# A change to a kernel

A Trainium2 kernel in raw Bass. Each change is traced through the code before it is run; then its result is given, and at the end why.

## The inputs

From the reference program:

~~~python
kernel_name = 'mk_prb_d2_jaxref_r8_09b2d6'
~~~

The reference program's inputs, by name, type and shape:

~~~text
L0_attn_x: float32 [8, 512, 128]
L0_attn_norm_w: float32 [128]
L0_attn_Wq: float32 [128, 128]
L0_attn_Wk: float32 [128, 128]
L0_attn_Wv: float32 [128, 128]
L0_attn_Wqf: float32 [8, 16]
L0_attn_Wkf: float32 [8, 16]
L0_attn_Wout: float32 [256, 128]
L0_ffn_w1_w: float32 [512, 128]
L0_ffn_w1_s: float32 [512]
L0_ffn_w2_w: float32 [512, 128]
L0_ffn_w2_s: float32 [512]
L0_ffn_h1_w: float32 [512, 512]
L0_ffn_h1_s: float32 [512]
L0_ffn_h2_w: float32 [512, 512]
L0_ffn_h2_s: float32 [512]
L0_ffn_w3_w: float32 [128, 512]
L0_ffn_w3_s: float32 [128]
L1_attn_Wq: float32 [128, 128]
L1_attn_bq: float32 [128]
L1_attn_Wk: float32 [128, 128]
L1_attn_bk: float32 [128]
L1_attn_Wv: float32 [128, 128]
L1_attn_bv: float32 [128]
L1_attn_Wo: float32 [128, 128]
L1_attn_bo: float32 [128]
L1_attn_ln_gamma: float32 [128]
L1_attn_ln_beta: float32 [128]
L1_ffn_Wg: float32 [8, 128]
L1_ffn_W1: float32 [8, 128, 512]
L1_ffn_b1: float32 [8, 512]
L1_ffn_W2: float32 [8, 512, 128]
L1_ffn_b2: float32 [8, 128]
~~~

## The kernel

This version passes the check below. Parts that the changes do not touch are left out, as marked.

~~~python
from contextlib import ExitStack
import math
import concourse.bass as bass
from concourse import mybir
F32 = mybir.dt.float32
F32R = mybir.dt.float32r
BF16 = mybir.dt.bfloat16
I32 = mybir.dt.int32
U32 = mybir.dt.uint32
ALU = mybir.AluOpType
ACT = mybir.ActivationFunctionType
AX_X = mybir.AxisListType.X
P = 128
NB, T = 8, 512
FIRST, LAST = 0, NB - 1
NT = T // P
H, D = 16, 8
G, HG = 4, 4
ROWS = 32
FC = 4
E = 8
WIN = 64
WQ = P + WIN
LIN, CAUSAL, SLIDE = range(3)
# ... lines 25 to 32 left out
SLIDE_N = {j: min(WQ, T - P * j) for j in range(NT)}
SLOTS = 4
LOW = 2 * NT * WQ
SENT, PLACED = 3 * 16, HG * 16
SETUP_LOADS, FIRST_LOADS, LATER_LOADS, EXPERT_LOADS = 5, 10, 21, 2
ROUTING = 6
K2 = 2
ROW = P + 2
STRIDE = NB * T + P
TILES = NB * T // P + E - 1
AFTER = E * STRIDE
REGION = AFTER + P * E
NOWHERE = 1 << 16
XB, OB, WB = 8, 4, 4
def tri_units(tag):
    return [f"{tag}{u}" for p in range(H // 2) for u in (f"{2 * p}a", f"{2 * p}b", f"{2 * p + 1}a", f"{2 * p + 1}b", f"_{p}")]
def slide_units(tag):
    return [f"{tag}{h}{u}" for h in range(H) for u in "ab"]
GROUP = 10
PAIRS = G * GROUP
LIN_UNITS, CMAX_UNITS, CAUSAL_UNITS = tri_units("lin"), tri_units("cmax"), tri_units("causal")
SMAX_UNITS, SLIDE_UNITS = slide_units("smax"), slide_units("slide")
HALF = PAIRS // 2
AHEAD, LEAD = 12, 8
def maxima(before):
    sliding = [("smax", n) for n in range(len(SMAX_UNITS))]
    return sliding[:AHEAD] + [("cmax", n) for n in range(PAIRS)] + sliding[AHEAD:] if before else sliding
def scores_by(before, d):
    if not before:
        return 8 + (PAIRS - 8) * d // (len(SMAX_UNITS) - 1)
    return LEAD * d // AHEAD if d < AHEAD else LEAD + 61 * (d + 1 - AHEAD) // 60
def third_at(before):
    return 8 if before else 0
def turned_by(d):
    return {AHEAD + HALF + 2: 0, AHEAD + PAIRS + 2: 1}.get(d)
# ... lines 68 to 73 stand in the diff
        n = a % PAIRS
        if a < PAIRS:
# ... lines 76 to 82 stand in the diff
            a += 1
        units += ["third_layer"] if d == third_at(before) else []
        units += [(SMAX_UNITS if kind == "smax" else CMAX_UNITS)[n]]
        units += ["prefix"] if d == 5 and before else []
        units += ["gatesT"] if (kind, n) == ("cmax", 7) else []
        units += [f"causal_max{turned_by(d)}"] if before and turned_by(d) is not None else []
    while a < 2 * PAIRS:
        units += score(a)
        a += 1
    return units
def slide_order(before, this, after):
    units = []
    for n in range(len(SLIDE_UNITS)):
        units += [SLIDE_UNITS[n]] if this else []
        units += [f"rows{CAUSAL}_2"] if n == 2 and before else []
        units += ["hT1", "xnT1"] if n == 4 and after else []
        units += ["q1", "k1"] if n == 8 and after else []
        units += [f"rows{CAUSAL}_3"] if n == 10 and before else []
        units += ["qm1"] if n == 10 and after else []
        units += [f"cols{CAUSAL}"] if n == 13 and before else []
        units += [f"{which}{c}" for c in range(FC) for which in ("gate", "up")] if n == 14 and after else []
        units += ["mixed_causal"] if n == 18 and before else []
        units += [f"rows{SLIDE}_{SLIDE_TURN[n]}"] if n in SLIDE_TURN and this else []
    return units
def dense_order(this, after):
    units = ["h1_0"] if after else []
    units += [f"rows{SLIDE}_2"] if this else []
    units += ["h1_1", "v1", "h1_2"] if after else []
    units += [f"rows{SLIDE}_3"] if this else []
    units += ["h1_3"] if after else []
    units += [f"cols{SLIDE}"] if this else []
    units += ["h2_0"] if after else []
    units += ["mixed_first"] if this else []
    units += ["h2_1"] if after else []
    units += ["h2_2"] if after else []
# ... lines 118 to 122 left out
def tail_order():
    units, a = ["prefix"], 0
    def score(n):
        return [CAUSAL_UNITS[n]] + ([f"rows{CAUSAL}_{CAUSAL_TURN[n]}"] if n in CAUSAL_TURN else [])
    for n in range(PAIRS):
# ... lines 128 to 131 left out
    for a in range(a, PAIRS):
# ... lines 133 to 137 left out
BANKS = 7
# ... lines 139 to 143 left out
def places_of(units):
    at, done, place = 0, [0] * BANKS, {}
    passed = "h1_1" if "h1_1" in units else f"cols{SLIDE}"
    for unit in units:
        at += -len(units) % BANKS if unit == passed else 0
        place[unit] = at % BANKS, done[at % BANKS]
        done[at % BANKS] += 1
        at += 1
    return place
# ... lines 153 to 172 left out
def build(nc, dram, out):
    with ExitStack() as ctx:
# ... lines 175 to 207 left out
        lg, lgs, ex, exs, gates, rank = (sb(n, [P, NT, E]) for n in ("lg", "lgs", "ex", "exs", "gates", "rank"))
        above, equal = (hrow[:, n:n + 2, :].rearrange("p a (b e) -> p (a b) e", e=E * E) for n in (0, 2))
        m1, gsum, rsum = (sb(n, [P, NT]) for n in ("m1", "gsum", "rsum"))
        gatesT = sb("gatesT_s", [P, T])
        picks, place = sb("picks", [P, NT + 1, K2 * E], BF16), sb("place", [P, NT, K2 * E])
        base, base0 = sb("base", [P, K2 * E]), sb("base0", [P, K2 * E])
        slot, slot_i = sb("slot", [P, NT * K2]), sb("slot_i", [P, NT * K2], U32)
# ... lines 215 to 243 left out
        counts = {
# ... lines 245 to 248 left out
            "divided0": 2 * G, "divided1": G, "divided2": G, "choice_laps": 13,
# ... lines 250 to 254 left out
            "x1_ready": 1, "shifted": 1, "exped": 1, "gated": 1, "picked": 1, "placed": 1, "rows_filled": 2, "gates_filled": 1,
# ... lines 256 to 265 left out
        S = {name: ctx.enter_context(nc.semaphore(name)) for name in counts}
        def due(name, sequence, count):
            (b, ahead), each = sequence, counts[name]
            return b * each + (ahead * each + count)
# ... lines 270 to 277 left out
        def full_sem(run, unit):
            return S[f"full{PLACE[run[0]][unit][0]}"]
        def taken_sem(run, unit):
            return S[f"taken{PLACE[run[0]][unit][0]}"]
        def full_at(run, unit):
            return in_bank(run, unit) + 1
        def taken_at(run, unit):
            return in_bank(run, unit) + 1
        def bank_of(run, unit):
            return bank[PLACE[run[0]][unit][0]]
# ... lines 288 to 302 left out
        def _(sp):
# ... lines 304 to 334 left out
            def split_and_send(run, sequence, name):
# ... lines 336 to 338 left out
                sp.wait_ge(taken_sem(run, name), taken_at(run, name))
# ... lines 340 to 343 left out
            def place_max(run, unit, mrow, to, sem):
                sp.wait_ge(taken_sem(run, unit), taken_at(run, unit))
# ... lines 346 to 353 left out
            def store(run, result_of):
                sp.wait_ge(taken_sem(run, "mixed_causal"), taken_at(run, "mixed_causal"))
# ... lines 356 to 361 left out
            def body(run, before, this, after):
# ... lines 363 to 365 left out
                if this:
                    place_max(run, "slide_max", mrow_s, Q1, "placed_s")
# ... lines 368 to 374 left out
                if after:
                    if this:
                        sp.wait_ge(taken_sem(run, SLIDE_UNITS[-1]), taken_at(run, SLIDE_UNITS[-1]))
# ... lines 378 to 420 left out
        def _(pe):
            def to_bank(run, unit):
                free = in_bank(run, unit)
                if not isinstance(free, int) or free > 0:
                    pe.wait_ge(taken_sem(run, unit), free)
                return bank_of(run, unit)
            def wait_taken(run, unit):
                pe.wait_ge(taken_sem(run, unit), taken_at(run, unit))
            def turn(run, unit, tile, rows=P):
# ... lines 430 to 432 left out
                mm.then_inc(full_sem(run, unit), 1)
            def project(run, unit, w, x):
                pe.matmul(to_bank(run, unit)[:, :], w, x, start=True, stop=True).then_inc(full_sem(run, unit), 1)
            def project_rows(run, unit, x, w, n=P):
# ... lines 437 to 439 left out
                mm.then_inc(full_sem(run, unit), 1)
            def dense(run, unit, w, src, c, parts=range(FC)):
                to = bank_of(run, unit) if parts[0] else to_bank(run, unit)
                for k in parts:
                    mm = pe.matmul(to[:, :], w[:, k, c * P:(c + 1) * P], src[k], start=(k == 0), stop=(k == FC - 1))
                if parts[-1] == FC - 1:
                    mm.then_inc(full_sem(run, unit), 1)
            def scores_into(run, unit, parts):
# ... lines 448 to 450 left out
                mm.then_inc(full_sem(run, unit), 1)
            def q_part(buf, h, a, n):
                return buf[:, h // HG, a:a + n]
            def slide_max(run, n):
# ... lines 455 to 509 left out
            def turn_max(run, unit, mx, last):
                wait_taken(run, last)
                pe.transpose(to_bank(run, unit)[0:mx.shape[1], 0:P], mx, ident[:, :]).then_inc(full_sem(run, unit), 1)
# ... lines 513 to 518 left out
            def mix_causal(run):
# ... lines 520 to 525 left out
                mm.then_inc(full_sem(run, "mixed_causal"), 1)
            def mix_first(run):
# ... lines 528 to 533 left out
                mm.then_inc(full_sem(run, "mixed_first"), 1)
            def third_layer(run):
# ... lines 536 to 539 left out
                        mm = pe.matmul(to[:, t * P:(t + 1) * P], hidden_c[k][:, t * P:(t + 1) * P], w3T[:, k, :], start=(k == 0), stop=(k == FC - 1))
                mm.then_inc(full_sem(run, "third_layer"), 1)
            def prefix(run, now):
                pe.wait_ge(S["picked"], due("picked", now, 1))
                to = to_bank(run, "prefix")
                width = (NT + 1) * K2 * E
                pe.matmul(to[:, 0:width], before_p[:, :], picks[:, :, :].rearrange("p t n -> p (t n)"), start=True, stop=False, skip_group_check=True)
                for t in range(NT):
                    at = (t + 1) * K2 * E
                    mm = pe.matmul(to[:, at:width].rearrange("p (t n) -> p t n", n=K2 * E), ones[:, :],
                                   picks[:, t, :].unsqueeze(1).to_broadcast([P, NT - t, K2 * E]), start=False, stop=t == NT - 1, skip_group_check=True)
                mm.then_inc(full_sem(run, "prefix"), 1)
            def turn_gates(run, sequence):
                pe.wait_ge(S["gated"], due("gated", sequence, 1))
                turn(run, "gatesT", lambda t: gates[:, t, :], rows=E)
            def pairs_stage(run, before):
                _, b = run
                now, previous = (b, 0), (b, -1)
                def linear(n):
                    tri_scores(run, LIN_UNITS, K1, QM, n)
                    if n in LIN_WEIGH:
                        weigh(now, LIN, LIN_WEIGH[n], (SLIDE, previous) if before else None)
                    if n in LIN_TURN:
                        turn_heads(run, now, LIN, LIN_TURN[n])
                def beside_causal(n):
                    if before:
                        causal(run, previous, n)
                    if n == 5:
                        turn_heads(run, now, LIN, 2)
                    if n == 7:
                        weigh(now, LIN, 3)
                    if n == 15:
                        turn_heads(run, now, LIN, 3)
                    if n == 21:
                        turn_attn(run, LIN)
                    if before and n in CAUSAL_WEIGH:
# ... lines 576 to 582 stand in the diff
                a = 0
                for d, (kind, n) in enumerate(maxima(before)):
                    while a < scores_by(before, d):
                        linear(a) if a < PAIRS else beside_causal(a - PAIRS)
                        a += 1
                    if d == third_at(before):
                        if not before:
                            pe.wait_ge(S["w3_scaled"], 1)
                        third_layer(run)
                    if (kind, n) == ("smax", 0):
                        pe.wait_ge(S["slots_q1"], due("slots_q1", now, 16))
                    if (kind, n) == ("cmax", 0):
                        pe.wait_ge(S["slots_k2"], due("slots_k2", previous, PLACED))
                        pe.wait_ge(S["slots_q2"], due("slots_q2", previous, 16))
                    slide_max(run, n) if kind == "smax" else causal_max(run, n)
                    if d == 5 and before:
                        prefix(run, previous)
                    if (kind, n) == ("cmax", 7):
                        turn_gates(run, previous)
                    if before and turned_by(d) is not None:
                        turn_causal_max(run, turned_by(d))
                while a < 2 * PAIRS:
                    beside_causal(a - PAIRS)
                    a += 1
            def slide_stage(run, before, this, after):
                _, b = run
                now, nxt, previous = (b, 0), (b, 1), (b, -1)
                if this:
                    pe.wait_ge(S["placed_s"], due("placed_s", now, PLACED))
                for n in range(len(SLIDE_UNITS)):
                    if this:
                        slide_scores(run, n)
                    if n == 2 and before:
                        turn_heads(run, previous, CAUSAL, 2)
                    if n == 4 and after:
# ... lines 618 to 695 left out
            def tail_stage(run):
                previous = (LAST, 0)
                prefix(run, previous)
# ... lines 699 to 707 left out
                for n in range(PAIRS):
# ... lines 709 to 716 left out
                for a in range(a, PAIRS):
# ... lines 718 to 781 left out
        def _(act):
            def evacuate(run, unit, to, func, scale=1.0, bias=0.0):
                act.wait_ge(full_sem(run, unit), full_at(run, unit))
                return act.activation(to, bank_of(run, unit)[:, :], func, scale=scale, bias=bias)
            def split_hi(run, sequence, name, bias=0.0):
                evacuate(run, name, parts_of[name][0], ACT.Identity, bias=bias).then_inc(S[f"hi_{name}"], 1)
            def probs_from(run, unit, to, func, scale, bias, n=512):
                act.wait_ge(full_sem(run, unit), full_at(run, unit))
                bank = bank_of(run, unit)[:, 0:n]
                if len(to.shape) == 3:
                    bank = bank.rearrange("p (a n) -> p a n", a=2)
                return act.activation(to, bank, func, scale=scale, bias=bias).then_inc(taken_sem(run, unit), 1)
# ... lines 794 to 799 left out
            def tri_unit(run, units, slot, n, func, scale, bias):
                half, u = n % 5 // 2, n % 5
                if u == 4:
                    to = slot.rearrange("p (h n) -> p h n", h=2)[:, :, 1024:PROBS]
                else:
                    to = slot[:, PROBS * half + 512 * (u % 2):PROBS * half + 512 * (u % 2 + 1)]
# ... lines 806 to 809 left out
            def gelu(run, unit, to, scale):
                evacuate(run, unit, to, ACT.Gelu, scale=scale).then_inc(taken_sem(run, unit), 1)
            def linear_stage(run, before):
                now = (run[1], 0)
                for n in range(PAIRS):
# ... lines 815 to 817 left out
                    slot = pair_slot(now, LIN, p) if n % 5 == 0 else slot_of(LIN, p)
                    tri_unit(run, LIN_UNITS, slot, n, ACT.Square, 0.5, 1.0)
# ... lines 820 to 824 left out
            def causal_stage(run, before):
                _, b = run
                now, previous = (b, 0), (b, -1)
                for n in range(PAIRS):
                    if before:
                        slot = pair_slot(previous, CAUSAL, n // 5, (LIN, now)) if n % 5 == 0 else slot_of(CAUSAL, n // 5)
                        tri_unit(run, CAUSAL_UNITS, slot, n, ACT.Exp, SCALE, 0.0)
# ... lines 832 to 835 left out
            def tail_stage(run):
                previous = (LAST, 0)
                for n in range(PAIRS):
                    slot = pair_slot(previous, CAUSAL, n // 5, (SLIDE, previous)) if n % 5 == 0 else slot_of(CAUSAL, n // 5)
                    tri_unit(run, CAUSAL_UNITS, slot, n, ACT.Exp, SCALE, 0.0)
            def slide_stage(run, before, this, after):
# ... lines 842 to 844 left out
                for n in range(len(SLIDE_UNITS)):
                    if this:
                        p, at = n // 4, NT * WQ * (n % 4 // 2) + 2 * WQ * (n % 2)
                        slot = pair_slot(now, SLIDE, p, other) if n % 4 == 0 else slot_of(SLIDE, p)
                        width = WQ + P if n % 2 else 2 * WQ
                        probs_from(run, SLIDE_UNITS[n], slot[:, at:at + width], ACT.Exp, SCALE, 0.0, width)
                    if n == 4 and after:
                        evacuate(run, "hT1", hT[:, :], ACT.Identity, scale=norm_w[:, 0:1]).then_inc(taken_sem(run, "hT1"), 1)
# ... lines 853 to 857 left out
                    if n == 14 and after:
                        for c in range(FC):
                            evacuate(run, f"gate{c}", hidden_a[c], ACT.Silu, scale=s1[:, c:c + 1]).then_inc(taken_sem(run, f"gate{c}"), 1)
            def dense_stage(run, this, after):
# ... lines 862 to 872 left out
                if this:
                    evacuate(run, "hT2", hT[:, :], ACT.Identity, scale=gamma[:, 0:1], bias=beta[:, 0:1]).then_inc(taken_sem(run, "hT2"), 1)
# ... lines 875 to 886 left out
                    act.wait_ge(taken_sem(run, "q2"), taken_at(run, "q2"))
                    act.dma_start(view[2], low.bitcast(F32)).then_inc(S["sent_q2"], 16)
                if after:
# ... lines 890 to 892 left out
                    act.wait_ge(taken_sem(run, "h2_3"), taken_at(run, "h2_3"))
                    act.sem_inc(S["hidden_ready"], 1)
# ... lines 895 to 941 left out
        def _(pool):
            def mask_tri(run, sequence, kind, units, p):
                pair = slot_of(kind, p).rearrange("p (h n) -> p h n", h=2)
                last_unit = units[5 * p + 4]
                pool.wait_ge(taken_sem(run, last_unit), taken_at(run, last_unit))
                for n in range(2):
                    three = pair[:, n, :].rearrange("p (n c) -> p n c", c=256)[:, 0:5:2, 0:P]
                    pool.affine_select(out=three, in_=three, compare_op=ALU.is_ge, fill=0.0, base=0,
                                       pattern=[[0, 3], [1, P]], channel_multiplier=-1)
                last = pair[:, :, TRI_AT[3]:TRI_AT[3] + P]
                pool.affine_select(out=last, in_=last, compare_op=ALU.is_ge, fill=0.0, base=0,
                                   pattern=[[0, 2], [1, P]], channel_multiplier=-1).then_inc(S[f"masked{kind}"], 1)
            def mask_slide(run, p):
                last_unit = SLIDE_UNITS[4 * p + 3]
                pool.wait_ge(taken_sem(run, last_unit), taken_at(run, last_unit))
                tiles = slot_of(SLIDE, p)[:, 0:2 * NT * WQ].rearrange("p (n c) -> p n c", c=WQ)
                near, far = tiles[:, :, 0:WIN], tiles[:, :, P:WQ]
                pool.affine_select(out=near, in_=near, compare_op=ALU.is_ge, fill=0.0, base=0,
                                   pattern=[[0, 2 * NT], [1, WIN]], channel_multiplier=-1)
                pool.affine_select(out=far, in_=far, compare_op=ALU.is_ge, fill=0.0, base=-WIN,
# ... lines 962 to 966 left out
            def add_input(sequence):
                pool.wait_ge(S["xn1"], due("xn1", sequence, 1))
                pool.tensor_tensor(xa[:, :, :], x_in[:, :, :], xn[:, :, :], ALU.add).then_inc(S["xa_ready"], 1)
            def fill_rows(now):
# ... lines 971 to 973 left out
                pool.tensor_copy(rows[:, :, :, 0:P], xn[:, :, :].unsqueeze(2).to_broadcast([P, NT, K2, P])).then_inc(S["rows_filled"], 1)
                pool.tensor_copy(rows[:, :, :, P + 1].bitcast(I32), token[:, :].unsqueeze(2).to_broadcast([P, NT, K2])).then_inc(S["rows_filled"], 1)
                pool.wait_ge(S["rows_filled"], due("rows_filled", now, 2))
                pool.tensor_scalar(token[:, :], token[:, :], float(T), None, ALU.add).then_inc(S["token_laps"], 1)
                pool.wait_ge(S["token_laps"], due("token_laps", now, 1))
            def send_row(now, n):
                if n == 0:
                    pool.wait_ge(S["gates_filled"], due("gates_filled", now, 1))
                    pool.wait_ge(S["placed"], due("placed", now, 1))
                pool.indirect_dma_start(out=sorted_rows, out_offset=bass.IndirectOffsetOnAxis(ap=slot_i[:, n:n + 1], axis=0),
# ... lines 984 to 987 left out
            def add_tile(i):
# ... lines 989 to 994 left out
                pool.indirect_dma_start(out=out.rearrange("b t d -> (b t) d"),
                                        out_offset=bass.IndirectOffsetOnAxis(ap=tile_rows[:, i % XB, P + 1:P + 2].bitcast(U32), axis=0),
                                        in_=tile_out[:, i % OB, :], in_offset=None, bounds_check=NB * T - 1, oob_is_err=False,
                                        compute_op=ALU.add).then_inc(S[f"tile_added{i % OB}"], 16)
            def body(run, before, this, after):
# ... lines 1000 to 1018 left out
                pool.tensor_tensor(y[:, :, :], x1[:, :, :], bo1[:, :].unsqueeze(1).to_broadcast([P, NT, P]), ALU.add)\
                    .then_inc(S["y_init"], 1)
                pool.wait_ge(S["shifted"], due("shifted", now, 1))
                pool.tensor_tensor(ex[:, :, :], euler[:, :, :], lgs[:, :, :], ALU.pow).then_inc(S["exped"], 1)
                fill_rows(now)
            def set_routing():
                pool.iota(counted[:, 0:NT], [[P, NT]], base=0, channel_multiplier=1).then_inc(S["routing_set"], 1)
# ... lines 1026 to 1029 left out
                for k in range(K2):
                    last = pool.iota(counted[:, E * k:E * (k + 1)], [[STRIDE, E]], base=REGION * k, channel_multiplier=0)
# ... lines 1032 to 1034 left out
                pool.tensor_copy(base[:, :], counted[:, 0:K2 * E]).then_inc(S["routing_set"], 1)
                pool.wait_ge(S["routing_set"], 4)
                pool.iota(counted[:, :], [[1, K2 * TILES]], base=0, channel_multiplier=0)
                pool.memset(picks[:, NT, :], 0.0)
# ... lines 1039 to 1042 left out
                pool.affine_select(out=before_p[:, :], in_=ones[:, :], compare_op=ALU.is_gt, fill=0.0, base=0,
# ... lines 1044 to 1062 left out
            pool.tensor_tensor(w3T[:, :, :], w3T[:, :, :], s3.unsqueeze(1).to_broadcast([P, FC, P]), ALU.mult).then_inc(S["w3_scaled"], 1)
# ... lines 1064 to 1078 left out
        def _(dve):
            def lap(name, sequence, n, ins):
                ins.then_inc(S[name], 1)
                dve.wait_ge(S[name], due(name, sequence, n))
            def stats(sequence, nth, src, eps_inner):
                for t in range(NT):
                    last = dve.bn_stats(bn[:, t, :], src[:, t, :])
                lap(f"norm{nth}_laps", sequence, 1, last)
                for t in range(NT):
                    last = dve.bn_aggr(mv[:, t, :], bn[:, t, :])
                lap(f"norm{nth}_laps", sequence, 2, last)
                dve.tensor_scalar(pw[:, 0, :], mv[:, :, 1], EPS_LN, None, ALU.add)
                dve.tensor_scalar(pw[:, 1, :], mv[:, :, 1], 1.0 + eps_inner, eps_inner * EPS_LN, ALU.mult, ALU.add)\
                    .then_inc(S[f"stats{nth}"], 1)
            def normalize(sequence, nth, src):
                for n, to, name in ((1, hrow, "hrow"), (0, xn, "xn")):
                    dve.wait_ge(S[f"powered{nth}"], due(f"powered{nth}", sequence, 2 - n))
                    for t in range(NT):
                        last = dve.tensor_scalar(to[:, t, :], src[:, t, :], mv[:, t, 0:1], rs[:, n, t:t + 1], ALU.subtract, ALU.mult)
# ... lines 1098 to 1101 left out
            def take(run, unit, to, view=lambda x: x[:, :]):
                dve.wait_ge(full_sem(run, unit), full_at(run, unit))
                dve.tensor_copy(to, view(bank_of(run, unit))).then_inc(taken_sem(run, unit), 1)
            def split_lo(run, sequence, name, bias=None):
                high, low = parts_of[name]
                dve.wait_ge(S[f"hi_{name}"], due(f"hi_{name}", sequence, 1))
                if bias is None:
                    ins = dve.tensor_tensor(low, bank_of(run, name)[:, :], high.bitcast(F32), ALU.subtract)
                else:
                    ins = dve.scalar_tensor_tensor(out=low, in0=bank_of(run, name)[:, :], scalar=bias, in1=high.bitcast(F32),
                                                   op0=ALU.add, op1=ALU.subtract)
                ins.then_inc(taken_sem(run, name), 1)
            def v_heads(bank):
                return bank[:, :].rearrange("p (n d) -> p n d", d=D)
            def row_max(run, unit, parts):
                dve.wait_ge(full_sem(run, unit), full_at(run, unit))
                beside = masked[PLACE[run[0]][unit][0]]
                for to, at, mask in parts:
                    n = mask.shape[1]
                    last = dve.tensor_tensor_reduce(beside[:, at:at + n], bank_of(run, unit)[:, at:at + n], mask, 1.0, NEG, ALU.add, ALU.max, to)
                last.then_inc(taken_sem(run, unit), 1)
            def slide_max(run, n):
# ... lines 1124 to 1142 left out
            def negate_max(run, unit, mrow):
                dve.wait_ge(full_sem(run, unit), full_at(run, unit))
                dve.tensor_scalar(mrow[:, :], bank_of(run, unit)[0:mrow.shape[0], 0:P], -1.0, None, ALU.mult).then_inc(taken_sem(run, unit), 1)
            def copy_heads(sequence, kind, g):
                dve.wait_ge(S[f"heads_out{kind}"], due(f"heads_out{kind}", sequence, g + 1))
                dve.tensor_copy(ot[:, g % 2, :], heads[:, :]).then_inc(S[f"heads_copied{kind}"], 1)
            def divide_rows(run, sequence, kind, g):
                unit = f"rows{kind}_{g}"
                dve.wait_ge(full_sem(run, unit), full_at(run, unit))
                rows_in = bank_of(run, unit)[:, :].rearrange("p (t i r) -> p t i r", t=NT, r=ROWS)
                if kind == LIN:
                    lap("divided0", sequence, 2 * g + 1, dve.tensor_scalar(den[:, :, :], rows_in[:, :, :, D], EPS_LIN, None, ALU.add))
                    lap("divided0", sequence, 2 * g + 2, dve.reciprocal(rden[:, :, :], den[:, :, :]))
                else:
                    lap(f"divided{kind}", sequence, g + 1, dve.reciprocal(rden[:, :, :], rows_in[:, :, :, D]))
                to = attn[:, :, HG * D * g:HG * D * (g + 1)].rearrange("p t (i d) -> p t i d", d=D)
                dve.tensor_tensor(to, rows_in[:, :, :, 0:D], rden[:, :, :].unsqueeze(3).to_broadcast([P, NT, HG, D]), ALU.mult)\
                    .then_inc(taken_sem(run, unit), 1)
            def mask_middle(run, p):
                last_unit = SLIDE_UNITS[4 * p + 3]
                dve.wait_ge(taken_sem(run, last_unit), taken_at(run, last_unit))
                middle = slot_of(SLIDE, p)[:, 0:2 * NT * WQ].rearrange("p (n c) -> p n c", c=WQ)[:, :, WIN:P]
                dve.tensor_tensor(middle, middle, slide_top[:, :].unsqueeze(1).to_broadcast([P, 2 * NT, WIN]), ALU.min).then_inc(S["slide_middle"], 1)
            def by_expert(x):
                return x.rearrange("p t (k e) -> p t k e", e=E)
            def shift_logits(run, now):
                dve.wait_ge(taken_sem(run, "logits"), taken_at(run, "logits"))
                lap("choice_laps", now, 1, dve.tensor_reduce(m1[:, :], lg[:, :, :], AX_X, ALU.max))
                dve.tensor_tensor(lgs[:, :, :], lg[:, :, :], m1[:, :].unsqueeze(2).to_broadcast([P, NT, E]), ALU.subtract).then_inc(S["shifted"], 1)
            def choose_experts(now):
                other, own = lg[:, :, :].unsqueeze(2).to_broadcast([P, NT, E, E]), lg[:, :, :].unsqueeze(3).to_broadcast([P, NT, E, E])
                above4, equal4 = (x[:, :, :].rearrange("p t (e j) -> p t e j", j=E) for x in (above, equal))
                dve.tensor_tensor(above4, other, own, ALU.is_gt)
                lap("choice_laps", now, 2, dve.tensor_tensor(equal4, other, own, ALU.is_equal))
                lap("choice_laps", now, 3, dve.tensor_tensor(equal[:, :, :], equal[:, :, :], earlier[:, :].unsqueeze(1).to_broadcast([P, NT, E * E]), ALU.mult))
                lap("choice_laps", now, 4, dve.tensor_tensor(above[:, :, :], above[:, :, :], equal[:, :, :], ALU.add))
                lap("choice_laps", now, 5, dve.tensor_reduce(rank[:, :, :], above4, AX_X, ALU.add))
                for k in range(K2):
# ... lines 1181 to 1208 stand in the diff
            def list_tiles():
                def lap_list(n, ins):
                    ins.then_inc(S["list_laps"], 1)
                    dve.wait_ge(S["list_laps"], n)
                KE, KT, J = K2 * E, K2 * TILES, TILES - E + 2
                at = 0
                views = []
                for size in (KE, J, KT, KE * J, KE, K2 * E * E, KE, KE, KE, KT * E, KT, KT):
                    views.append(work[:, at:at + size])
                    at += size
                assert at <= WB * T
                n_rows, steps, tile_no, more, tiles, befores, starts, ends, jumps, done, expert, row = views
                def by_k(x):
                    return x.rearrange("p (k e) -> p k e", k=K2)
                dve.tensor_copy(tile_no, counted[:, :])
                lap_list(1, dve.tensor_tensor(n_rows, base[:, :], base0[:, :], ALU.subtract))
                lap_list(2, dve.tensor_scalar(steps, tile_no[:, 0:J], float(P), None, ALU.mult))
                lap_list(3, dve.tensor_tensor(more.rearrange("p (n j) -> p n j", j=J), n_rows.unsqueeze(2).to_broadcast([P, KE, J]),
                                              steps.unsqueeze(1).to_broadcast([P, KE, J]), ALU.is_gt))
                lap_list(4, dve.tensor_reduce(tiles, more.rearrange("p (n j) -> p n j", j=J), AX_X, ALU.add))
                four = befores.rearrange("p (k e j) -> p k e j", k=K2, j=E)
                lap_list(5, dve.tensor_tensor(four, by_k(tiles).unsqueeze(2).to_broadcast([P, K2, E, E]),
                                              earlier[:, :].rearrange("p (e j) -> p e j", j=E).unsqueeze(1).to_broadcast([P, K2, E, E]), ALU.mult))
                lap_list(6, dve.tensor_reduce(by_k(starts), four, AX_X, ALU.add))
                dve.tensor_tensor(ends, starts, tiles, ALU.add)
                lap_list(7, dve.tensor_scalar(jumps, tiles, -float(P), float(STRIDE), ALU.mult, ALU.add))
                past = done.rearrange("p (k i e) -> p k i e", k=K2, e=E)
                lap_list(8, dve.tensor_tensor(past, tile_no[:, 0:TILES].unsqueeze(1).unsqueeze(3).to_broadcast([P, K2, TILES, E]),
                                              by_k(ends).unsqueeze(2).to_broadcast([P, K2, TILES, E]), ALU.is_ge))
                lap_list(9, dve.tensor_reduce(by_k(expert), past, AX_X, ALU.add))
                lap_list(10, dve.tensor_scalar(expert, expert, float(E - 1), None, ALU.min))
                dve.tensor_copy(list_e[:, :], expert)
                lap_list(11, dve.tensor_tensor(past, past, by_k(jumps).unsqueeze(2).to_broadcast([P, K2, TILES, E]), ALU.mult))
                lap_list(12, dve.tensor_reduce(by_k(row), past, AX_X, ALU.add))
                lap_list(13, dve.scalar_tensor_tensor(out=row, in0=tile_no, scalar=float(P), in1=row, op0=ALU.mult, op1=ALU.add))
                lap_list(14, dve.tensor_scalar(row[:, TILES:KT], row[:, TILES:KT], float(REGION - P * TILES), None, ALU.add))
                lap_list(15, dve.tensor_copy(list_r[:, :], row))
                dve.sem_inc(S["lists_ready"], 1)
            def stage_tile(i):
                if i == 0:
                    dve.wait_ge(S["expert_weights"], 16 * EXPERT_LOADS)
                if i >= WB:
                    dve.wait_ge(S["tile_out_full"], i - WB + 1)
                e = dve.value_load(list_e[0:1, i:i + 1], min_val=0, max_val=E - 1)
                dve.tensor_copy(w_in[:, i % WB, :].unsqueeze(1), W1[:, bass.ds(e, 1), :])
                dve.tensor_copy(tile_b1[:, i % WB, :].unsqueeze(1), b1[:, :].rearrange("p (e c) -> p e c", c=FC)[:, bass.ds(e, 1), :])
                dve.tensor_copy(w_out[:, i % WB, :].unsqueeze(1), W2[:, :, :, :].rearrange("p e c n -> p e (c n)")[:, bass.ds(e, 1), :])\
                    .then_inc(S["tile_staged"], 1)
            def take_xT(i):
                dve.wait_ge(S["tile_turned"], i + 1)
                dve.tensor_copy(tile_xT[:, i % 2, :], tile_xT_bank(i)).then_inc(S["tile_xT_ready"], 1)
            def add_mixed(run, sequence):
                dve.wait_ge(S["y_init"], due("y_init", sequence, 1))
                dve.wait_ge(full_sem(run, "mixed_causal"), full_at(run, "mixed_causal"))
                dve.tensor_tensor(y[:, :, :], bank_of(run, "mixed_causal")[:, :].rearrange("p (t n) -> p t n", n=P), y[:, :, :], ALU.add)\
                    .then_inc(taken_sem(run, "mixed_causal"), 1)
            def gate(run, c):
                dve.wait_ge(taken_sem(run, f"gate{c}"), taken_at(run, f"gate{c}"))
                dve.wait_ge(full_sem(run, f"up{c}"), full_at(run, f"up{c}"))
                dve.scalar_tensor_tensor(out=hidden_a[c], in0=bank_of(run, f"up{c}")[:, :], scalar=s2[:, c:c + 1],
                                         in1=hidden_a[c], op0=ALU.mult, op1=ALU.mult).then_inc(taken_sem(run, f"up{c}"), 1)
            def take_gates(run):
                take(run, "gatesT", gatesT[0:E, :], lambda x: x[0:E, :])
# ... lines 1272 to 1279 stand in the diff
                        divide_rows(run, now, LIN, LIN_TURN[a])
                    if a == PAIRS + 5:
                        divide_rows(run, now, LIN, 2)
                    if a == PAIRS + 15:
                        divide_rows(run, now, LIN, 3)
                    if a == PAIRS + 21:
# ... lines 1286 to 1292 stand in the diff
                a = 0
                for d, (kind, n) in enumerate(maxima(before)):
                    while a < scores_by(before, d):
                        beside_scores(a)
                        a += 1
                    if d == third_at(before):
                        dve.wait_ge(S["xa_ready"], due("xa_ready", now, 1))
                        dve.wait_ge(full_sem(run, "third_layer"), full_at(run, "third_layer"))
# ... lines 1301 to 1306 stand in the diff
                    if (kind, n) == ("cmax", 7):
                        take_gates(run)
                    if before and turned_by(d) is not None:
                        negate_max(run, f"causal_max{turned_by(d)}", mrow_c[turned_by(d)])
                while a < 2 * PAIRS:
                    beside_scores(a)
                    a += 1
            def slide_stage(run, before, this, after):
                _, b = run
                now, nxt, previous = (b, 0), (b, 1), (b, -1)
                if after and this:
                    normalize(nxt, 1, x_in)
                for n in range(len(SLIDE_UNITS)):
                    if n == 5 and before:
                        divide_rows(run, previous, CAUSAL, 2)
                    if n == 6 and after:
                        take(run, "xnT1", xnT[:, :])
                    if n == 8 and before:
                        copy_heads(previous, CAUSAL, 3)
                    if n == 9 and after:
                        split_lo(run, nxt, "q1")
                        split_lo(run, nxt, "k1")
                    if n == 12 and before:
                        divide_rows(run, previous, CAUSAL, 3)
                    if n == 12 and after:
                        split_lo(run, nxt, "qm1")
                    if n == 15 and before:
                        take(run, f"cols{CAUSAL}", attnT[:, CAUSAL, :])
                    if n in (14, 22, 31) and this:
                        copy_heads(now, SLIDE, (n - 14) // 8)
                    if n == 16 and after:
                        for c in range(FC):
                            gate(run, c)
                    if n in (18, 26) and this:
                        divide_rows(run, now, SLIDE, (n - 18) // 8)
                    if n == 19 and before:
                        add_mixed(run, previous)
                    if n % 4 == 2 and n > 2 and this:
                        mask_middle(run, n // 4 - 1)
                if this:
                    mask_middle(run, H // 2 - 1)
            def dense_stage(run, this, after):
                _, b = run
                now, nxt = (b, 0), (b, 1)
                if this:
                    divide_rows(run, now, SLIDE, 2)
                    copy_heads(now, SLIDE, 3)
                if after:
                    take(run, "v1", V1[:, :, :, 0:D].rearrange("p t h d -> p (t h) d"), v_heads)
                if this:
                    divide_rows(run, now, SLIDE, 3)
                    take(run, f"cols{SLIDE}", attnT[:, SLIDE, :])
                    dve.wait_ge(full_sem(run, "mixed_first"), full_at(run, "mixed_first"))
                    dve.tensor_tensor(x1[:, :, :], bank_of(run, "mixed_first")[:, :].rearrange("p (t n) -> p t n", n=P), xs[:, :, :], ALU.add)\
                        .then_inc(taken_sem(run, "mixed_first"), 1)
                    dve.wait_ge(taken_sem(run, "mixed_first"), taken_at(run, "mixed_first"))
                    dve.sem_inc(S["x1_ready"], 1)
                    stats(now, 2, x1, EPS_LN)
                    normalize(now, 2, x1)
                    split_lo(run, now, "k2", bk1[:, 0:1])
                    split_lo(run, now, "q2", bq1[:, 0:1])
                    take(run, "xnT2", xnT[:, :])
                    dve.wait_ge(full_sem(run, "v2"), full_at(run, "v2"))
                    dve.tensor_tensor(V2[:, :, :, 0:D], bank_of(run, "v2")[:, :].rearrange("p (t h d) -> p t h d", t=NT, d=D),
                                      bv1[:, :].rearrange("p (h d) -> p h d", d=D).unsqueeze(1).to_broadcast([P, NT, H, D]), ALU.add)\
                        .then_inc(taken_sem(run, "v2"), 1)
                    take(run, "logits", lg[:, :, :], lambda x: x[:, 0:NT * E].rearrange("p (t e) -> p t e", e=E))
                    shift_logits(run, now)
# ... lines 1375 to 1383 stand in the diff
                        copy_heads(previous, CAUSAL, n // 10 - 1)
                    if n in CAUSAL_TURN:
                        divide_rows(run, previous, CAUSAL, CAUSAL_TURN[n])
                for n in range(PAIRS):
                    while a < tail_scores_by(n):
                        beside_scores(a)
                        a += 1
                    causal_max(run, n)
                    if n == 7:
                        take_gates(run)
                    if n == HALF + 2:
                        negate_max(run, "causal_max0", mrow_c[0])
                for a in range(a, PAIRS):
                    if a == 12:
                        negate_max(run, "causal_max1", mrow_c[1])
                        list_tiles()
                    beside_scores(a)
                divide_rows(run, previous, CAUSAL, 2)
                copy_heads(previous, CAUSAL, 3)
                divide_rows(run, previous, CAUSAL, 3)
                take(run, f"cols{CAUSAL}", attnT[:, CAUSAL, :])
                add_mixed(run, previous)
            dve.memset(heads[:, :], 0.0)
            dve.memset(mx_c[:, :], 0.0)
            dve.memset(mx_s[:, :], 0.0)
            dve.memset(K1[:, 0:H // 2, :].bitcast(F32), 0.0).then_inc(S["keys1_cleared"], 1)
            dve.wait_ge(S["setup_weights"], 16 * SETUP_LOADS)
            dve.wait_ge(S["setup_pe"], 1)
            dve.tensor_tensor(bdm, bank[0][:, 0:P], blocks, ALU.mult).then_inc(S["setup_dve"], 1)
            dve.wait_ge(S["cleared"], 1)
            dve.wait_ge(S["setup_pe"], 2)
            dve.tensor_copy(wqm[:, :], bank[0][:, P:2 * P]).then_inc(S["setup_done"], 1)
            first_stats((0, 0))
            normalize((0, 0), 1, x_in)
            dve.wait_ge(S["first_weights"], 16 * FIRST_LOADS)
            dve.tensor_copy(causal_neg[:, T - P:T], causal_f)
            dve.tensor_scalar(slide_top[:, :], slide_f[:, WIN:P], -1.0, HUGE, ALU.is_ge, ALU.mult)
# ... lines 1421 to 1480 left out
~~~

## The check

Each version is built for the chip and then run in the instruction-level simulator with its race detector on. The run must end, and the outputs must be finite and agree with the reference within bounds. A version can fail by a data race, a semaphore race, a deadlock, NaN or inf, wrong values, a read of memory that it has not written, or a refusal by the build. The simulator fills memory that was never written with NaN and refuses most reads of bytes that still belong to an earlier tile.

## Change 1, to the kernel above

~~~diff
--- before.py
+++ after.py
@@ -68,6 +68,8 @@
 LIN_WEIGH, LIN_TURN = {16: 0, 26: 1, 36: 2}, {23: 0, 33: 1}
 CAUSAL_WEIGH, CAUSAL_TURN = {16: 0, 26: 1, 36: 2}, {23: 0, 33: 1}
 SLIDE_WEIGH, SLIDE_TURN = {12: 0, 20: 1, 30: 2}, {17: 0, 25: 1}
+def turned_at(before):
+    return 31 if before else 0
 def pairs_order(before):
     units, a = [], 0
     def score(a):
@@ -76,7 +78,7 @@
             return [LIN_UNITS[n]] + ([f"rows{LIN}_{LIN_TURN[n]}"] if n in LIN_TURN else [])
         return ([CAUSAL_UNITS[n]] if before else []) + ([f"rows{LIN}_2"] if n == 5 else []) + ([f"rows{LIN}_3"] if n == 15 else []) +\
             ([f"cols{LIN}"] if n == 21 else []) + ([f"rows{CAUSAL}_{CAUSAL_TURN[n]}"] if before and n in CAUSAL_TURN else []) +\
-            (["slide_max"] if n == 31 else [])
+            (["slide_max"] if n == turned_at(before) else [])
     for d, (kind, n) in enumerate(maxima(before)):
         while a < scores_by(before, d):
             units += score(a)
@@ -576,7 +578,7 @@
                         weigh(previous, CAUSAL, CAUSAL_WEIGH[n], (LIN, now))
                     if before and n in CAUSAL_TURN:
                         turn_heads(run, previous, CAUSAL, CAUSAL_TURN[n])
-                    if n == 31:
+                    if n == turned_at(before):
                         turn_max(run, "slide_max", mx_s[:, :], SMAX_UNITS[-1])
                 pe.wait_ge(S["slots_k1"], due("slots_k1", now, PLACED))
                 pe.wait_ge(S["slots_qm1"], due("slots_qm1", now, 16))
@@ -1181,28 +1183,27 @@
                     last = dve.tensor_scalar(picks[:, 0:NT, E * k:E * (k + 1)], rank[:, :, :], float(k), None, ALU.is_equal)
                 last.then_inc(S["picked"], 1)
                 dve.wait_ge(S["picked"], due("picked", now, 1))
+            def place_rows(run, now):
+                wide = by_expert(place[:, :, :])
+                dve.wait_ge(full_sem(run, "prefix"), full_at(run, "prefix"))
+                prefix = bank_of(run, "prefix")[:, 0:(NT + 1) * K2 * E].rearrange("p (t n) -> p t n", t=NT + 1)
+                lap("choice_laps", now, 6, dve.tensor_tensor(place[:, :, :], prefix[:, 0:NT, :], base[:, :].unsqueeze(1).to_broadcast([P, NT, K2 * E]), ALU.add))
+                dve.tensor_tensor(base[:, :], prefix[:, NT, :], base[:, :], ALU.add).then_inc(taken_sem(run, "prefix"), 1)
+                lap("choice_laps", now, 7, dve.tensor_tensor(place[:, :, :], place[:, :, :], picks[:, 0:NT, :], ALU.mult))
+                dve.wait_ge(S["rows_filled"], due("rows_filled", now, 2))
+                lap("choice_laps", now, 8, dve.tensor_reduce(slot[:, :].rearrange("p (t k) -> p t k", k=K2), wide, AX_X, ALU.add))
+                lap("choice_laps", now, 9, dve.tensor_copy(slot_i[:, :], slot[:, :]))
+                dve.sem_inc(S["placed"], 1)
             def weigh_experts(now):
                 wide, flat = by_expert(place[:, :, :]), by_expert(picks[:, 0:NT, :])
                 dve.wait_ge(S["exped"], due("exped", now, 1))
-                lap("choice_laps", now, 6, dve.scalar_tensor_tensor(out=exs[:, :, :], in0=rank[:, :, :], scalar=1.5, in1=ex[:, :, :], op0=ALU.is_lt, op1=ALU.mult))
-                lap("choice_laps", now, 7, dve.tensor_reduce(gsum[:, :], exs[:, :, :], AX_X, ALU.add))
-                lap("choice_laps", now, 8, dve.reciprocal(rsum[:, :], gsum[:, :]))
+                lap("choice_laps", now, 10, dve.scalar_tensor_tensor(out=exs[:, :, :], in0=rank[:, :, :], scalar=1.5, in1=ex[:, :, :], op0=ALU.is_lt, op1=ALU.mult))
+                lap("choice_laps", now, 11, dve.tensor_reduce(gsum[:, :], exs[:, :, :], AX_X, ALU.add))
+                lap("choice_laps", now, 12, dve.reciprocal(rsum[:, :], gsum[:, :]))
                 dve.tensor_tensor(gates[:, :, :], exs[:, :, :], rsum[:, :].unsqueeze(2).to_broadcast([P, NT, E]), ALU.mult).then_inc(S["gated"], 1)
                 dve.wait_ge(S["gated"], due("gated", now, 1))
-                lap("choice_laps", now, 9, dve.tensor_tensor(wide, flat, gates[:, :, :].unsqueeze(2).to_broadcast([P, NT, K2, E]), ALU.mult))
-                dve.wait_ge(S["rows_filled"], due("rows_filled", now, 2))
+                lap("choice_laps", now, 13, dve.tensor_tensor(wide, flat, gates[:, :, :].unsqueeze(2).to_broadcast([P, NT, K2, E]), ALU.mult))
                 dve.tensor_reduce(rows[:, :, :, P], wide, AX_X, ALU.add).then_inc(S["gates_filled"], 1)
-            def place_rows(run, now):
-                wide = by_expert(place[:, :, :])
-                dve.wait_ge(S["gates_filled"], due("gates_filled", now, 1))
-                dve.wait_ge(full_sem(run, "prefix"), full_at(run, "prefix"))
-                prefix = bank_of(run, "prefix")[:, 0:(NT + 1) * K2 * E].rearrange("p (t n) -> p t n", t=NT + 1)
-                lap("choice_laps", now, 10, dve.tensor_tensor(place[:, :, :], prefix[:, 0:NT, :], base[:, :].unsqueeze(1).to_broadcast([P, NT, K2 * E]), ALU.add))
-                dve.tensor_tensor(base[:, :], prefix[:, NT, :], base[:, :], ALU.add).then_inc(taken_sem(run, "prefix"), 1)
-                lap("choice_laps", now, 11, dve.tensor_tensor(place[:, :, :], place[:, :, :], picks[:, 0:NT, :], ALU.mult))
-                lap("choice_laps", now, 12, dve.tensor_reduce(slot[:, :].rearrange("p (t k) -> p t k", k=K2), wide, AX_X, ALU.add))
-                lap("choice_laps", now, 13, dve.tensor_copy(slot_i[:, :], slot[:, :]))
-                dve.sem_inc(S["placed"], 1)
             def count_pads(run):
                 dve.wait_ge(taken_sem(run, "prefix"), taken_at(run, "prefix"))
                 dve.tensor_scalar(pad_i[:, :], base[:, :], lane[:, 0:1], None, ALU.add).then_inc(S["pads_counted"], 1)
@@ -1272,8 +1273,6 @@
             def pairs_stage(run, before, after):
                 _, b = run
                 now, previous = (b, 0), (b, -1)
-                if before:
-                    weigh_experts(previous)
                 def beside_scores(a):
                     n = a % PAIRS
                     if a in LIN_TURN:
@@ -1286,7 +1285,7 @@
                         take(run, f"cols{LIN}", attnT[:, LIN, :])
                     if a >= PAIRS and n in CAUSAL_TURN and before:
                         divide_rows(run, previous, CAUSAL, CAUSAL_TURN[n])
-                    if a == PAIRS + 31:
+                    if a == PAIRS + turned_at(before):
                         negate_max(run, "slide_max", mrow_s)
                         if after:
                             first_stats((b, 1))
@@ -1301,6 +1300,8 @@
                         dve.sem_inc(S["third_added"], 1)
                         dve.tensor_tensor(xs[:, :, :], bank_of(run, "third_layer")[:, :].rearrange("p (t n) -> p t n", n=P), xa[:, :, :], ALU.add)\
                             .then_inc(taken_sem(run, "third_layer"), 1)
+                        if before:
+                            weigh_experts(previous)
                     slide_max(run, n) if kind == "smax" else causal_max(run, n)
                     if d == 5 and before:
                         place_rows(run, previous)
@@ -1375,9 +1376,9 @@
                     choose_experts(now)
             def tail_stage(run):
                 previous = (LAST, 0)
-                weigh_experts(previous)
                 place_rows(run, previous)
                 count_pads(run)
+                weigh_experts(previous)
                 a = 0
                 def beside_scores(n):
                     if n in (18, 28, 38):
~~~

### Trace

1. Hunks in order.
   - New `turned_at(before)`: 31 or 0.
   - `pairs_order`: unit `"slide_max"` is listed at that n, so banks and in-bank counts move in runs without `before`.
   - PE `beside_causal`: `turn_max` of `mx_s` moves to the same n.
   - DVE `place_rows`: now laps 6 to 9 of `choice_laps`, with a wait on `rows_filled` in place of `gates_filled`. `weigh_experts`: now laps 10 to 13, with its `rows_filled` wait gone.
   - DVE `pairs_stage`: the opening `weigh_experts(previous)` goes. `negate_max` and `first_stats` move with `turned_at`. `weigh_experts(previous)` reappears after the `xs` add at `third_at`.
   - DVE `tail_stage`: `weigh_experts` goes after `place_rows` and `count_pads`.

2. `turned_at` with `before` false: is the unit listed after the last sliding maximum?
   - `maxima(False)` has 32 entries. `scores_by(False, d)` is `8 + 32*d//31`: 8 at d=0, 23 at d=15, 40 at d=31.
   - Before `slide_max(run, 31)` the score counter a is therefore 40, and a=40 (n=0) is handled only in the closing `while a < 2 * PAIRS`.
   - The list has `SMAX_UNITS[31]`, then `slide_max`, then `rows0_2` at n=5. PE runs `beside_causal(0)` with `turn_max`, then n=5. DVE runs `negate_max` at a=PAIRS+0, then `divide_rows` at PAIRS+5. All three orders agree.
   - With `before` true the value stays 31, so nothing moves there.

3. Can banks or counts disagree after the move? `places_of` assigns `at % BANKS` from the list, and PE, DVE and SP all look the unit up by name. The list length is unchanged, so the padding at `h1_1` and the totals per bank are unchanged. `to_bank` still waits for the preceding occupant's `taken` count. That settles the bank question.

4. Is `mx_s` complete when it is transposed at n=0?
   - `turn_max` starts with `wait_taken(run, last)` on `SMAX_UNITS[-1]`, and `row_max` attaches that increment to its last reduction. DVE issues the 32 maxima in order, and Vector instructions run from a strict FIFO.
   - The wait was the same at n=31. Its distance from the producer is now short, but the guard is a completion semaphore, not distance.

5. Does the earlier `place_max` overwrite `Q1` while it is in use?
   - SP waits for `taken` of `slide_max`, which follows every sliding maximum's evacuation. The remaining linear scores read `K1, QM` (`tri_scores(run, LIN_UNITS, K1, QM, n)`), and all forty were issued by a=39 anyway.
   - `Q1` is next read in the sliding stage, behind `placed_s`. The write meets no printed reader.

6. Can PE stall for ever at n=0? It waits for DVE to take `SMAX_UNITS[-1]`. Before that DVE needs `rows0_0` and `rows0_1`, turned at linear 23 and 33, both already issued by PE. No cycle appears.

   `first_stats((b, 1))` now runs before `divide_rows` LIN 2 in run 0. Its body and the load of `x_in` are left out. The printed readers of `x_in` are `add_input`, the statistics and `normalize`; DVE waited for `xa_ready` at d=0, after the add that reads `x_in`. Nothing printed ties that load to LIN groups 2 and 3.

7. Laps: `shift_logits` gives 1, `choose_experts` 2 to 5, `place_rows` 6 to 9, `weigh_experts` 10 to 13.
   - `counts` says 13. In a pairs stage `place_rows` comes at d=5 and `weigh_experts` at d=8, so the numbers rise in program order.
   - In the tail the order is `place_rows`, `count_pads`, `weigh_experts`, again rising.

8. `place` is scratch for both functions. Does one spoil the other?
   - `place_rows` writes it at laps 6 and 7 and reads it at lap 8, each followed by its own wait. Lap 13 writes `wide` over the same bytes only after lap 12.
   - The final reduction into `rows[:, :, :, P]` reads lap 13's result after its wait. The next writer is lap 6 of the next sequence, many waited laps later.
   - `slot_i` is cast from `slot` at lap 9, so later use of `place` leaves it alone.

9. The removed `rows_filled` wait in `weigh_experts`: who now protects `rows[..., P]`?
   - `place_rows` for the same sequence waits `due("rows_filled", now, 2)` earlier in the same DVE stream. In a pairs stage it is at d=5 against d=8; in the tail it is called first. The wait therefore covers the later write.
   - The same wait precedes laps 8 and 9, which overwrite `slot` and `slot_i`.
   - The removed `gates_filled` wait had ordered `place` between the two functions; with the order reversed, lap 8's own wait does that work.

10. Readers of results that are now later.
    - `gates` goes to PE in `turn_gates` behind `gated`, at `("cmax", 7)`, which is d = 12 + 7 = 19; d=8 comes before it.
    - In the tail, DVE finishes `weigh_experts` before the loop whose n=7 takes the gates.
    - `ex` and `rank` must last until d=8. `rank` is rewritten by `choose_experts`, and `ex` by Pool after the next `shifted`; both follow in the dense stage. `above` and `equal` alias `hrow`, but `weigh_experts` reads only `rank`, `ex`, `picks` and its own buffers.

11. Could the delay close a loop through Pool?
    - `send_row(now, 0)` waits for `gates_filled` and `placed`. Formerly both came by d=5; now `gates_filled` comes at d=8, after `dve.wait_ge(S["xa_ready"], ...)`, and `xa_ready` comes from Pool's `add_input`.
    - If Pool issued `send_row(previous, 0)` before `add_input(now)`, the two would wait on each other. The Pool order lies in the left-out part of `body`, so it cannot be decided here.
    - `add_input` needs only `xn1`, available from the previous sliding stage, so nothing printed forces it behind the sends.
    - PE's third layer at d=8 follows only five linear scores and uses no Pool mask from them, so that side adds no loop.

12. `place_rows` also waits for `prefix`. PE issues it after the maximum at d=5, matching DVE, and `picked` was raised in the dense stage. The waits on `exped` and `rows_filled` come from the previous run's `fill_rows` path, and DVE reaches them later than before. In the tail PE starts with `prefix`, and DVE starts with `place_rows`.

13. Operands: the moved instructions keep their shapes and dtypes. `prefix` remains the only PSUM tensor input of its two additions. No new buffer is added.

14. Weighing. No fault is established by the printed lines. The riskiest new access is the write to `rows[:, :, :, P]` without its own wait; the `rows_filled` wait in `place_rows`, earlier in DVE order, closes it. The remaining doubt is a deadlock through Pool's unseen order of `send_row` and `add_input`, with a smaller one over the earlier `first_stats`. The forecast is a pass.

Verdict before the run: it passes the check (chance of passing: 75 in 100).

### Result

The version passed the check. It also gave the right result on a Trainium2 chip.

## Why change 1 passed

A near version failed with a data race:

~~~text
RaceCondition: Single-core race (core 0)
WRITE(slot_i) without proper synchronization with prior op READ(slot_i) that updates rows_sent to 16, but this WRITE only waited on rows_sent >= 0.
Prior Instruction I-14145 :  PL DMACopy out=[dt.float32@sorted_rows_set:[[130, 69632], [1, 130]]] in=[dt.float32@rows_set:[[1040, 128], [1, 130]], dt.uint32@slot_i_set:[[8, 128], [1, 1]], R[Pool_last_index_14143]] queue=qPoolDynamic mode=Copy oob_is_err=True cce_op=AluOpType.bypass single_packet=False ant_dge_precooked=False  update:S[rows_sent]+=16
[cut]
~~~

From that version to this one:

~~~diff
--- before.py
+++ after.py
@@ -1191,4 +1191,5 @@
                 dve.tensor_tensor(base[:, :], prefix[:, NT, :], base[:, :], ALU.add).then_inc(taken_sem(run, "prefix"), 1)
                 lap("choice_laps", now, 7, dve.tensor_tensor(place[:, :, :], place[:, :, :], picks[:, 0:NT, :], ALU.mult))
+                dve.wait_ge(S["rows_filled"], due("rows_filled", now, 2))
                 lap("choice_laps", now, 8, dve.tensor_reduce(slot[:, :].rearrange("p (t k) -> p t k", k=K2), wide, AX_X, ALU.add))
                 lap("choice_laps", now, 9, dve.tensor_copy(slot_i[:, :], slot[:, :]))
@@ -1203,5 +1204,4 @@
                 dve.wait_ge(S["gated"], due("gated", now, 1))
                 lap("choice_laps", now, 13, dve.tensor_tensor(wide, flat, gates[:, :, :].unsqueeze(2).to_broadcast([P, NT, K2, E]), ALU.mult))
-                dve.wait_ge(S["rows_filled"], due("rows_filled", now, 2))
                 dve.tensor_reduce(rows[:, :, :, P], wide, AX_X, ALU.add).then_inc(S["gates_filled"], 1)
             def count_pads(run):
~~~

The easiest place to break was the cast `dve.tensor_copy(slot_i[:, :], slot[:, :])` at lap 9. Pool's `indirect_dma_start` in `send_row` reads `slot_i[:, n:n + 1]` as offsets, so DVE may overwrite `slot_i` only after the previous sequence's sends have completed. The line that orders this is `dve.wait_ge(S["rows_filled"], due("rows_filled", now, 2))`, now in `place_rows` ahead of laps 8 and 9.

In the near version that wait stood in `weigh_experts`, after lap 13. Since `place_rows` runs first, the cast was reached with no such wait. The message shows it: WRITE(slot_i) against a Pool DMACopy that reads `slot_i` and "updates rows_sent to 16", while the write "only waited on rows_sent >= 0". DVE has no printed wait on `rows_sent`, so the order most likely passes through Pool: a `rows_sent` wait in the left-out start of `fill_rows`, then the `rows_filled` increments.

Before the change, `weigh_experts` ran before `place_rows`, with its own `rows_filled` wait, so the cast was covered. The moved wait also still precedes the later write of `rows[:, :, :, P]`, because both functions run on DVE in order.

The trace in hindsight. The forecast was right. Step 9 decided it: it placed the `rows_filled` wait ahead of laps 8 and 9 and of the `rows` write. It did not name the send's read of `slot_i`, and step 14 ranked "`rows[:, :, :, P]`" as riskiest; the near version failed on `slot_i`.

Step 9 is right that the removed `gates_filled` wait had ordered `place` between the two functions: the reduction that raised it read `place`, which the old lap 10 then overwrote. It left out that the `rows_filled` wait removed from `weigh_experts` had also covered the cast into `slot_i`.

The pass settles the Pool deadlock and `first_stats` doubts of steps 11 and 6, which rested on left-out lines.

To carry over. When two functions on one engine swap order, list every buffer that each writes and check that the wait which released it for overwriting, here `rows_filled` for `slot_i`, still comes before the first of those writes.
